# A change to a kernel

A Trainium2 kernel in raw Bass. Each change is traced through the code before it is run; then its result is given, and at the end why.

## The inputs

From the reference program:

~~~python
kernel_name = 'mk_decoder_preln_d2_seqx_r8_137bc7'
~~~

The reference program's inputs, by name, type and shape:

~~~text
x: float32 [2, 256, 128]
ctx_768: float32 [2, 512, 96]
L0_attn_mask: bool [256, 256]
L0_attn_Wq: float32 [128, 128]
L0_attn_Wk: float32 [128, 128]
L0_attn_Wv: float32 [128, 128]
L0_attn_Wout: float32 [128, 128]
L0_xattn_Wq: float32 [128, 512]
L0_xattn_Wk: float32 [96, 512]
L0_xattn_Wv: float32 [96, 512]
L0_xattn_Wout: float32 [512, 128]
L0_xattn_bout: float32 [128]
L0_ffn_g_info: float32 [12, 2, 128]
L0_ffn_W_qkv: float32 [128, 384]
L0_ffn_W_proj: float32 [128, 128]
L0_ffn_b_proj: float32 [128]
L1_attn_Wq: float32 [128, 128]
L1_attn_Wk: float32 [128, 128]
L1_attn_Wv: float32 [128, 128]
L1_attn_Wbeta: float32 [128, 16]
L1_attn_Wg: float32 [128, 128]
L1_attn_Wout: float32 [128, 128]
L1_attn_ln_g: float32 [128]
L1_attn_ln_b: float32 [128]
L1_xattn_Wq: float32 [128, 1024]
L1_xattn_Wk: float32 [96, 1024]
L1_xattn_Wv: float32 [96, 1024]
L1_xattn_Wo: float32 [1024, 128]
L1_xattn_bo: float32 [128]
L1_ffn_W_fc: float32 [512, 128]
L1_ffn_ln_w: float32 [512]
L1_ffn_ln_b: float32 [512]
L1_ffn_W_proj: float32 [128, 512]
~~~

## The kernel

This version passes the check below. Parts that the changes do not touch are left out, as marked.

~~~python
from contextlib import ExitStack
import numpy as np
import concourse.bass as bass
from concourse import mybir
ALU = mybir.AluOpType
ACT = mybir.ActivationFunctionType
AX = mybir.AxisListType.X
AXY = mybir.AxisListType.XY
F32 = mybir.dt.float32
F16 = mybir.dt.float16
P = 128
B = 2
S = 256
T = B * S
NT = T // P
D = 128
SC = 512
DC = 96
NC_T = B * SC // P
REG = 5
H16 = 16
LN_EPS = 1e-5
LN_EXP = "natural_log_exp_and_others"
BIG = 32768.0
C_ID, C_BLK, C_BIAS = 0, 128, 132
NCF = C_BIAS + 4
R_SEL, R_POS, R_NEG = 0, 8 * 128, 9 * 128
NCH = 10 * 128
def constants():
# ... lines 30 to 36 left out
    for j in range(8):
        half[:, R_SEL + j * P:R_SEL + (j + 1) * P] = p[:, None] == (p[None, :] // 8) * 8 + j
    half[0, R_POS:R_POS + P] = p % 32 == 25
    half[0, R_NEG:R_NEG + P] = p % 32 == 26
    return c, half
class Phase:
    def __init__(self, name, heads, dh, layer):
        self.name, self.heads, self.dh, self.layer = name, heads, dh, layer
        self.small = dh == 8
        self.U = heads // (4 if self.small else 2)
        self.scale = dh ** -0.5
PHASES = {ph.name: ph for ph in (
    Phase("attn0", 16, 8, 0), Phase("cross0", 8, 64, 1), Phase("mixer", 16, 8, 2), Phase("cross1", 16, 64, 4))}
def job(kind, ph="", b=0, u=0, i=0):
    return kind, ph, b, u, i
def prepare(name, b, p):
    return job("prep" if PHASES[name].small else "Q", name, b, p)
WITHIN = ("S", "turn", "mask", "M", "PV", "dT", "den", "div", "norm", "put", "prep", "Q")
def attentions(*parts):
    units = [(name, b, u, k0) for name, b, k0 in parts for u in range(PHASES[name].U)]
    steps = {s: [] for s in range(-10, 2 * len(units) + 2)}
    for k, (name, b, u, start) in enumerate(units):
        def put(step, late, kind, i=0):
            steps[max(step, start + late + 2 * u, -10)].append(job(kind, name, b, u, i))
        never = -100
        if PHASES[name].small:
            if u % 2 == 0:
                steps[max(2 * k - 9, start + u, -10)].append(job("prep", name, b, u // 2))
            put(2 * k - 7, 1, "mask")
            put(2 * k - 5, 2, "M", 0)
            put(2 * k - 4, 3, "M", 1)
            put(2 * k - 3, 4, "turn")
        else:
            if u % 2 == 0:
                steps[max(2 * k - 6, start + u, -10)].append(job("Q", name, b, u // 2))
            put(2 * k - 5, 1, "M", 0)
            put(2 * k - 4, 2, "M", 1)
            put(2 * k - 3, 3, "turn")
        for i in range(2):
            put(2 * k + i, never, "S", i)
        if PHASES[name].small:
            for kind, step in (("PV", 2), ("dT", 3), ("div", 3)):
                put(2 * k + step, never, kind)
        else:
            for kind, step, i in (("PV", 1, 0), ("PV", 2, 1), ("den", 3, 0), ("norm", 3, 0)):
                put(2 * k + step, never, kind, i)
    for s, js in steps.items():
        js.sort(key=lambda j: WITHIN.index(j[0]))
        n = sum(WITHIN.index(j[0]) < WITHIN.index("put") for j in js)
        steps[s] = (js[:n], [], js[n:])
    return steps
def place_in(steps, jobs):
    for s, js in jobs.items():
        steps[s][1].extend(js)
def line(steps):
    return [j for s in sorted(steps) for part in steps[s] for j in part]
def norm_jobs(n, b):
    return [job("ln", "", b, n), job("ln2", "", b, n), job("xt", "", b, n)]
def small_tail(name, b):
    return [job("zT", name, b), job("out", name, b)]
def cross_tail(name, b):
    return [job("out", name, b)]
def mixer_front(b):
    return norm_jobs(2, b) + [job("qt", "mixer", b), job("kq", "mixer", b), job("sim", "mixer", b),
                              job("simT", "mixer", b), job("vs", "mixer", b)]
def registers(b):
    return [job(k, "mixer", b) for k in ("qx", "rs", "rt", "rv")]
def delta(b):
    return norm_jobs(3, b) + [job(k, "", b) for k in ("dp", "dg", "dn", "dt")] + \
        [job("sp", "", b, m) for m in range(4)] + [job(k, "", b) for k in ("oT", "dl", "dl2", "yT", "dout")]
def feed(b):
    return norm_jobs(5, b) + [job(k, "", b) for k in ("ff1", "fl", "fl2", "fT", "ff2")]
def schedule():
    a0, x0, f0, y1 = "attn0", "cross0", "mixer", "cross1"
    K0, K1 = ([job("K", n, 0, u) for u in range(PHASES[n].U)] for n in (x0, y1))
    V0, V1 = [job("V", x0, 0, i) for i in range(4)], [job("V", y1, 0, i) for i in range(8)]
    def norm(n, b):
        return [[j] for j in norm_jobs(n, b)]
    one = attentions((a0, 0, -9), (a0, 1, -3), (x0, 0, 12), (x0, 1, 20))
    (ln, ln2, xt), (ln_, ln2_, xt_) = norm(0, 0), norm(0, 1)
    head = ln + ln_ + ln2 + xt + [job("kq", a0, 0)]
    place_in(one, {-8: ln2_, -7: xt_, -4: [job("kq", a0, 1)], -2: [job("vs", a0, 0)], -1: [job("vs", a0, 1)], 0: [job("ctx")]})
    (ln, ln2, xt), (ln_, ln2_, xt_) = norm(1, 0), norm(1, 1)
    (mln, mln2, mxt) = norm(2, 0)
    zT, out = small_tail(a0, 0)
    zT_, out_ = small_tail(a0, 1)
    mix = mixer_front(0)[3:]
    place_in(one, {
        3: [K0[0]], 6: [K0[1]], 8: [K0[2]],
        9: [zT, V0[0]], 10: [out] + ln + [V0[1]], 11: ln2 + [V0[2]] + xt, 12: [K0[3]],
        17: [zT_], 18: [out_] + ln_, 19: ln2_ + [V0[3]] + xt_,
        25: cross_tail(x0, 0) + mln, 26: mln2, 27: mxt, 28: mix[:2], 29: mix[2:3], 31: mix[3:]})
    (ln, ln2, xt) = norm(2, 1)
    qt, kq, sim, simT, vs = mixer_front(1)[3:]
    classes = cross_tail(x0, 1) + ln + V1[0:2] + ln2 + xt + [qt, sim, kq, V1[2], simT, vs, job("cls", f0)] + V1[3:5]
    two = attentions((f0, 0, -9), (f0, 1, -4))
    qx, rs, rt, rv = registers(0)
    qx_, rs_, rt_, rv_ = registers(1)
    (ln, ln2, xt), (ln_, ln2_, xt_), (ln4, ln24, xt4) = norm(3, 0), norm(3, 1), norm(4, 0)
    zT, out = small_tail(f0, 0)
    zT_, out_ = small_tail(f0, 1)
    dp, dg, dn, dt, s0, s1, s2, s3, oT, dl, dl2, yT, dout = delta(0)[3:]
    place_in(two, {
        -9: [V1[5]], -6: K1[0:1], -4: K1[1:2], -2: K1[2:3], -1: K1[3:4],
        1: [qx], 3: [rs], 7: [rt], 9: [rv, zT], 10: [out, qx_] + ln, 11: ln2 + [rs_], 12: xt, 13: [dp], 14: [dg, dn, rt_],
        16: [dt], 17: [s0]})
    ends = [rv_, zT_, s1, K1[4], s2, out_] + ln_ + [V1[6], s3, K1[5], oT, dl] + ln2_ + xt_ + [dl2, K1[6], yT, V1[7], dout] \
        + ln4 + [K1[7]] + ln24 + xt4
    three = attentions((y1, 0, -9), (y1, 1, 11))
    dp, dg, dn, dt, s0, s1, s2, s3, oT, dl, dl2, yT, dout = delta(1)[3:]
    (ln, ln2, xt), (ln_, ln2_, xt_) = norm(4, 1), norm(5, 0)
    ff1, fl, fl2, fT, ff2 = feed(0)[3:]
    tern = [job("tern", i=i) for i in range(2)]
    place_in(three, {
        -6: [dp], -4: [dg, dn], -2: [dt], -1: [s0], 0: [s1], 1: [s2], 2: [s3], 4: [oT], 5: [dl], 6: [dl2],
        7: [yT], 8: [dout] + ln, 9: ln2, 10: xt,
        13: [job("gsum")], 14: [job("tg")], 15: tern[:1], 16: [job("tt")], 18: cross_tail(y1, 0) + ln_, 19: ln2_, 20: xt_,
        21: tern[1:], 22: [job("tt", i=1)], 23: [ff1], 24: [job("bt"), fl], 25: [fl2], 26: [fT], 28: [ff2]})
    return head + line(one) + classes + line(two) + ends + line(three) + cross_tail(y1, 1) + feed(1)
INPUTS = {
    "x": (B, S, D), "ctx": (B, SC, DC),
    "a_Wq": (D, D), "a_Wk": (D, D), "a_Wv": (D, D), "a_Wo": (D, D),
    "c0_Wq": (D, 512), "c0_Wk": (DC, 512), "c0_Wv": (DC, 512), "c0_Wo": (512, D), "c0_bo": (D,),
    "m_g": (12, 2, D), "m_Wqkv": (D, 3 * D), "m_Wo": (D, D), "m_bo": (D,),
    "d_Wq": (D, D), "d_Wk": (D, D), "d_Wv": (D, D), "d_Wbeta": (D, H16), "d_Wg": (D, D), "d_Wo": (D, D),
    "d_lng": (D,), "d_lnb": (D,),
    "c1_Wq": (D, 1024), "c1_Wk": (DC, 1024), "c1_Wv": (DC, 1024), "c1_Wo": (1024, D), "c1_bo": (D,),
    "f_Wfc": (512, D), "f_lnw": (512,), "f_lnb": (512,), "f_Wpj": (D, 512),
}
def decoder(nc, g, cf, ch, out):
    plan = schedule()
    BANKS = {k: n for n, ks in ((2, ("prep", "M", "S", "ctx", "K", "V", "dp", "dt", "sp", "ff1", "fT")),
                                (1, ("xt", "kq", "vs", "turn", "Q", "zT", "out", "qt", "simT", "qx", "rs", "rt", "rv", "dg", "oT",
                                     "yT", "dout", "ff2", "tg", "tt", "bt", "dT"))) for k in ks}
    nth, place, seen, banks, until = {}, {}, {}, {}, {}
    at, count_of, holder = 0, [0] * 6, [None] * 6
    for j in plan:
        seen[j[0]] = seen.get(j[0], 0) + 1
        nth[j] = seen[j[0]]
        n = 1 if j[0] == "PV" and PHASES[j[1]].small else BANKS.get(j[0], 0)
        if n:
            if at + n > 6:
# ... lines 179 to 185 left out
    for kind, name, b, u, i in plan:
# ... lines 187 to 196 left out
    def count(kind, ph="", b=0, u=0, i=0):
        return nth[kind, ph, b, u, i]
    with ExitStack() as ctx:
        def sb(name, shape, dt=F32):
            return ctx.enter_context(nc.sbuf_tensor(name, shape, dt))
        sems = {}
        def sem(name):
            if name not in sems:
                sems[name] = ctx.enter_context(nc.semaphore(name))
            return sems[name]
# ... lines 207 to 220 left out
        spread = sb("spread", [P, 1024])
        spread_k, spread_q = ({part: spread[:, (2 * x + k) * 256:(2 * x + k + 1) * 256].bitcast(F16)
                               for k, part in enumerate("hl")} for x in range(2))
        wo2 = {"cross0": sb("wo_c0", [P, 4, D]), "cross1": spread[:].rearrange("p (u n) -> p u n", u=8)}
        brow = {n: sb("brow_" + n, [1, D]) for n in ("cross0", "mixer", "cross1", "feed")}
# ... lines 226 to 228 left out
        qg, qgsq = sb("qg", [P, D]), sb("qgsq", [P, D])
        x = sb("x", [P, NT, D])
        xn = sb("xn", [P, NT, D])
        xnT = sb("xnT", [P, T])
        stats = sb("stats", [P, NT, 6])
        mv = sb("mv", [P, 8, NT, 2])
        rstd, rt1, rt2 = sb("rstd", [P, 8, NT]), sb("rt1", [P, 8, NT]), sb("rt2", [P, 8, NT])
        ctxT = sb("ctxT", [DC, NC_T * P])
        V = sb("V", [P, NC_T, 1024])
        Khl_a = sb("Khl_a", [P, 2, 4, B * SC], F16)
        Qhl = sb("Qhl", [P, 3, 2, T], F16)
        Pc = sb("Pc", [P, 4, 1024])
        Psum = sb("Psum", [P, 2, 512])
        Zs = sb("Zs", [P, 2, 512])
        mxw = sb("mxw", [P, 2, 2, P])
        negm = sb("negm", [P, 2, S], F16)
        one_row = sb("one_row", [P, P], F16)
        small_kv = sb("small_kv", [P, 4096])
        V8 = small_kv[:, 0:2048].rearrange("p (t h c) -> p t h c", t=NT, h=16)
        KQ = small_kv[:, 2048:4096].bitcast(F16).rearrange("p (x u t) -> p x u t", x=2, u=4)
        Khl_b = small_kv[:].bitcast(F16).rearrange("p (x u t) -> p x u t", x=2, u=4)
        Qm = sb("Qm", [P, 4, 4, S], F16)
        mx8 = sb("mx8", [P, 2, 2, 4])
        mrow = sb("mrow", [4, 2, S], F16)
        Ps = sb("Ps", [P, 4, 1024])
        zn_late = Ps[:].rearrange("p a (u t) -> p (a u) t", u=2)
        mid = sb("mid", [P, 2048])
        hl16 = mid[:, 0:1024].bitcast(F16).rearrange("p (b x t) -> p b x t", b=B, x=2)
        Zc = sb("Zc", [P, 2, S])
        zt = sb("zt", [P, NT, 16, 8])
        zTb = zt[:].rearrange("p (b t) h d -> p b (t h d)", b=B)
        rd8 = sb("rd8", [P, 2, 2, 4])
        gn, n2 = sb("gn", [P, 3, H16]), sb("n2", [P, B, 3, 2 * H16])
        dot, sim = sb("dot", [P, B, 2 * H16]), sb("sim", [P, NT])
        simrow = zTb[0:1, :, :]
        ext = sb("ext", [1, 4])
        cls_q, cls_k = (Psum[0:1, k, :].bitcast(F16).rearrange("p (c b s) -> p c b s", c=2, b=B) for k in range(2))
        qx = sb("qx", [P, B, 4, REG], F16)
        Qx = sb("Qx", [P, B, 4, 32], F16)
        mreg = sb("mreg", [P, B, 3])
        Preg = mid[:, 1024:1536].rearrange("p (b s) -> p b s", b=B)
        PregT = mid[:, 1536:2048].rearrange("p (b k q) -> p b k q", b=B, k=2)
        scratch = sb("scratch", [P, 5120])
        def room(a, n):
            return scratch[:, a:a + n]
# ... lines 274 to 302 left out
        fcT, pjT = mid[:, 1536:1792].bitcast(F16), mid[:, 1792:2048].bitcast(F16)
        def keys(name, part, u):
            return (Khl_a if u < 4 else Khl_b)[:, part, u % 4, :]
        PS = ctx.enter_context(nc.psum_tensor("PS", [P, 6, 512], F32))
        ACC = ctx.enter_context(nc.psum_tensor("ACC", [P, 2, 512], F32))
        def slot(j):
            return PS[:, banks[j][0]:banks[j][0] + banks[j][2], :]
        def freed(j):
            return sem(f"bank_free{banks[j][0]}")
        def after(engine, kind, name="", b=0, u=0, i=0):
            first, n, _ = banks[kind, name, b, u, i]
            engine.wait_ge(sem(f"bank_free{first}"), n)
        def tiles(b):
            return range(2 * b, 2 * b + 2)
        def cols(b):
            return slice(b * S, (b + 1) * S)
        def tok(r):
            return r.rearrange("p (t d) -> p t d", t=2)
# ... lines 321 to 325 left out
            def load(dst, src, name):
                sp.dma_start(dst, src).then_inc(sem(name), 16)
            def bcast(v):
                return v.unsqueeze(0).to_broadcast([P, v.shape[0]])
            def row(v):
                return v.unsqueeze(0)
# ... lines 332 to 385 left out
        def _(pool):
            v = nc.gpsimd
            done = {}
            def alone(ins, name):
                done[name] = done.get(name, 0) + 1
                ins.then_inc(sem(name), 1)
                pool.wait_ge(sem(name), done[name])
# ... lines 393 to 423 left out
            for j in plan:
# ... lines 425 to 427 left out
                elif kind == "dg":
# ... lines 429 to 435 left out
                    for k, w in enumerate((lng, lnb)):
                        v.tensor_tensor(tok(d_gate_w[k]), tok(d_gate[2]),
                                        w[:].unsqueeze(1).to_broadcast([P, 2, D]), ALU.mult).then_inc(sem("gates_set"), 1)
                elif kind == "sp":
                    n = nth[j]
# ... lines 441 to 460 left out
        def _(pe):
            mm, transpose = nc.tensor.matmul, nc.tensor.transpose
            def take(j):
                for first, n in until[j]:
                    pe.wait_ge(sem(f"bank_free{first}"), n)
                return slot(j)
            def turn_tokens(dst, src):
                for t in range(2):
                    last = transpose(dst[:, t * P:(t + 1) * P], src(t), ident)
                return last
            def by_token(dst, w, b, width=P):
                for k, t in enumerate(tiles(b)):
                    last = mm(dst[:, k * width:(k + 1) * width], xnT[:, t * P:(t + 1) * P], w, start=True, stop=True)
                return last
            def maxima(j):
                kind, name, b, u, i = j
                small = PHASES[name].small
                if i == 0:
                    if small:
                        pe.wait_ge(sem("masked"), 4 * count("mask", name, b, u))
                    else:
                        after(pe, "Q", name, b, u // 2)
# ... lines 483 to 495 left out
                last.then_inc(sem("ring"), 1)
            def scores(j):
# ... lines 498 to 505 left out
                        last = mm(dst[:, k, :], KQ[:, 0, u, b * S + k * P:b * S + (k + 1) * P],
                                  Qm[:, c % 4, 2 * i:2 * i + 2, :], start=True, stop=True)
                else:
                    q = Qhl[:, qbuf[name, b, u // 2], :, (u % 2) * S:(u % 2 + 1) * S]
                    for k in range(2):
                        kt = slice(b * SC + (2 * i + k) * P, b * SC + (2 * i + k + 1) * P)
                        for n, (kp, qp) in enumerate(((0, 0), (0, 1), (1, 0))):
                            for e in range(2):
                                r = slice(64 * e, 64 * e + 64)
                                mm(dst[:, e, k * S:(k + 1) * S], keys(name, kp, u)[r, kt], q[r, qp, :],
                                   start=(n == 0 and k == 0), stop=False)
                    if i == 0:
                        after(pe, "turn", name, b, u)
                    for e in range(2):
                        r = slice(64 * e, 64 * e + 64)
                        last = mm(dst[:, e, :], one_row[r, :], negm[r, c % 2, :].unsqueeze(1).to_broadcast([64, 2, S]),
                                  start=False, stop=True)
                last.then_inc(sem("ring"), 1)
            def values(j):
                kind, name, b, u, i = j
                if PHASES[name].small:
                    c = rank[True, name, b, u]
                    after(pe, "S", name, b, u, 0)
                    after(pe, "S", name, b, u, 1)
                    after(pe, "vs", name, b)
                    dst = take(j)
                    for k in range(2):
                        for h in range(4):
                            last = mm(dst[32 * h:32 * h + 32, 0, 0:S], V8[:, 2 * b + k, 4 * u + h, :],
                                      Ps[:, 2 * (c % 2) + h // 2, (2 * k + h % 2) * S:(2 * k + h % 2 + 1) * S],
                                      start=(k == 0), stop=(k == 1), tile_position=(0, 32 * h))
                    last.then_inc(sem("ring"), 1)
                    return
                c = rank[False, name, b, u]
                after(pe, "S", name, b, u, i)
                if i == 0:
                    if c >= 2:
                        pe.wait_ge(sem("norm_done"), count("norm", *halves[False][c - 2]))
                    after(pe, "V", name, 0, 2 * b + 1 if name == "cross0" else 4 * b + 3)
                for k in range(2):
                    kt = 2 * i + k
                    for e in range(2):
                        last = mm(ACC[64 * e:64 * e + 64, c % 2, 0:S], V[:, b * 4 + kt, (2 * u + e) * 64:(2 * u + e + 1) * 64],
                                  Pc[:, 2 * (c % 2) + i, (2 * e + k) * S:(2 * e + k + 1) * S],
                                  start=(kt == 0), stop=(kt == 3), tile_position=(0, 64 * e))
                last.then_inc(sem("pv_cross"), 1)
            for j in plan:
# ... lines 553 to 558 left out
                        pe.wait_ge(sem("one_row_set"), 3)
# ... lines 560 to 562 left out
                elif kind == "turn":
# ... lines 564 to 568 left out
                    if small:
                        turn_tokens(dst[0:4, 0, :], lambda t: mx8[:, c % 2, t, :]).then_inc(sem("ring"), 1)
                    else:
                        turn_tokens(dst[:, 0, :], lambda t: mxw[:, c % 2, t, :]).then_inc(sem("ring"), 1)
                elif kind == "den":
                    c = rank[False, name, b, u]
# ... lines 575 to 579 left out
                elif kind == "dT":
                    c = rank[True, name, b, u]
                    after(pe, "PV", name, b, u)
                    dst = take(j)
                    turn_tokens(dst[:, 0, :], lambda t: Zc[:, c % 2, t * P:(t + 1) * P]).then_inc(sem("ring"), 1)
                elif kind == "xt":
                    if u == 0 and b == 0:
                        pe.wait_ge(sem("cst_in"), 16)
                    pe.wait_ge(sem("xn_done"), count("ln2", "", b, u))
                    dst = take(j)
                    turn_tokens(dst[:, 0, :], lambda t: xn[:, 2 * b + t, :]).then_inc(sem("ring"), 1)
                elif kind == "kq":
                    after(pe, "xt", "", b, PHASES[name].layer)
# ... lines 593 to 600 left out
                    mm(dst[:, 0, S:2 * S], wq, xnT[:, cols(b)], start=True, stop=True).then_inc(sem("ring"), 1)
# ... lines 602 to 617 left out
                    last.then_inc(sem("ring"), 1)
# ... lines 619 to 622 left out
                        .then_inc(sem("ring"), 1)
# ... lines 624 to 629 left out
                    last.then_inc(sem("ring"), 1)
# ... lines 631 to 637 left out
                    last.then_inc(sem("ring"), 1)
# ... lines 639 to 646 left out
                    last.then_inc(sem("ring"), 1)
# ... lines 648 to 654 left out
                    last.then_inc(sem("ring"), 1)
# ... lines 656 to 661 left out
                        .then_inc(sem("ring"), 1)
# ... lines 663 to 671 left out
                    last.then_inc(sem("ring"), 1)
                elif kind == "out":
                    pe.wait_ge(sem("norm_done"), count("norm", name, b, last_unit[name]))
                    pe.wait_ge(sem("wo0_in" if name == "cross0" else "wo1_in"), 32)
                    dst = take(j)
# ... lines 677 to 682 left out
                    last.then_inc(sem("ring"), 1)
# ... lines 684 to 687 left out
                    by_token(dst[:, 0, :], wqkv[:, 0:D], b).then_inc(sem("ring"), 1)
# ... lines 689 to 693 left out
                    last.then_inc(sem("ring"), 1)
# ... lines 695 to 702 left out
                    last.then_inc(sem("ring"), 1)
# ... lines 704 to 710 left out
                    last.then_inc(sem("ring"), 1)
                elif kind == "rt":
                    pe.wait_ge(sem("reg_done"), b + 1)
                    dst = take(j)
                    turn_tokens(dst[:, 0, :], lambda t: Preg[:, b, t * P:(t + 1) * P]).then_inc(sem("ring"), 1)
                elif kind == "rv":
                    after(pe, "rt", name, b)
# ... lines 718 to 724 left out
                    last.then_inc(sem("ring"), 1)
# ... lines 726 to 732 left out
                    by_token(dst[:, 1, S:S + 2 * H16], wbeta[:], b, H16).then_inc(sem("ring"), 1)
# ... lines 734 to 741 left out
                    last.then_inc(sem("ring"), 1)
# ... lines 743 to 752 left out
                    last.then_inc(sem("ring"), 1)
                elif kind == "oT":
                    pe.wait_ge(sem("d_sum"), b + 1)
                    dst = take(j)
                    turn_tokens(dst[:, 0, :], lambda t: d_acc[:, t * P:(t + 1) * P]).then_inc(sem("ring"), 1)
                elif kind == "yT":
                    pe.wait_ge(sem("d_y"), b + 1)
                    dst = take(j)
                    turn_tokens(dst[:, 0, :], lambda t: d_otok[:, t, :]).then_inc(sem("ring"), 1)
                elif kind == "dout":
                    after(pe, "yT", "", b)
# ... lines 764 to 767 left out
                    last.then_inc(sem("ring"), 1)
# ... lines 769 to 773 left out
                    transpose(dst[:, 0, 8:16], lnrows[:], ident[0:8, 0:8]).then_inc(sem("ring"), 1)
# ... lines 775 to 779 left out
                    last.then_inc(sem("ring"), 1)
# ... lines 781 to 788 left out
                    last.then_inc(sem("ring"), 1)
# ... lines 790 to 797 left out
                    last.then_inc(sem("ring"), 1)
# ... lines 799 to 804 left out
                    last.then_inc(sem("ring"), 1)
# ... lines 806 to 818 left out
                    last.then_inc(sem("ring"), 1)
        @block.scalar
        def _(act):
            A = nc.scalar.activation
            chain = [0]
            def then(ins):
                chain[0] += 1
                ins.then_inc(sem("act_step"), 1)
                act.wait_ge(sem("act_step"), chain[0])
            def arrived(j):
                act.wait_ge(sem("ring"), place[j] + 1)
                return slot(j)
            def inverse_root(k, b):
                t = slice(2 * b, 2 * b + 2)
                then(A(rt1[:, k, t], rt2[:, k, t], ACT.Ln))
                return A(rstd[:, k, t], rt1[:, k, t], ACT.Exp, scale=-0.5)
            nc.scalar.preload_act_table_set(LN_EXP)
            for j in plan:
                kind, name, b, u, i = j
                if kind == "S":
# ... lines 839 to 841 left out
                    if i == 0 and c >= 2:
                        if small:
                            after(act, "PV", *halves[True][c - 2])
                        else:
                            act.wait_ge(sem("pv_cross"), count("PV", *halves[False][c - 2], 1))
                            act.wait_ge(sem("sums_done"), 3 * (c - 1))
                    to = (Ps if small else Pc)[:, 2 * (c % 2) + i, :]
                    e = A(to, src.rearrange("p a c -> p (a c)"), ACT.Exp, scale=PHASES[name].scale)
                    e.then_inc(freed(j), 1)
                elif kind == "turn":
                    small = PHASES[name].small
                    c = rank[small, name, b, u]
                    src = arrived(j)
                    if small:
                        if c >= 2:
                            act.wait_ge(sem(f"rows{c % 2}"), 64 * (c // 2))
                        A(mrow[:, c % 2, :], src[0:4, 0, 0:S], ACT.Identity).then_inc(freed(j), 1)
                    else:
                        A(negm[:, c % 2, :], src[:, 0, 0:S], ACT.Identity, scale=-1.0).then_inc(freed(j), 1)
                elif kind == "PV" and PHASES[name].small:
                    c = rank[True, name, b, u]
                    src = arrived(j)
                    A(Zc[:, c % 2, :], src[:, 0, 0:S], ACT.Identity).then_inc(freed(j), 1)
                elif kind == "den":
                    c = rank[False, name, b, u]
                    act.wait_ge(sem("den_ready"), nth[j])
                    if c >= 2:
                        act.wait_ge(sem("norm_done"), count("norm", *halves[False][c - 2]))
                    then(A(Zs[:, c % 2, 0:S], ACC[:, c % 2, S:2 * S], ACT.Ln))
                    A(Zs[:, c % 2, S:2 * S], Zs[:, c % 2, 0:S], ACT.Exp, scale=-1.0).then_inc(sem("inv_done"), 1)
                elif kind == "ln":
                    act.wait_ge(sem("var_done"), nth[j])
                    inverse_root(u, b).then_inc(sem("root_done"), 1)
                elif kind == "xt":
                    src = arrived(j)
                    if u == 5:
                        A(x5[:, 0, cols(b)], src[:, 0, 0:S], ACT.Identity).then_inc(sem("x5_high"), 1)
                    else:
                        A(xnT[:, cols(b)], src[:, 0, 0:S], ACT.Identity).then_inc(freed(j), 1)
                elif kind == "kq":
                    src = arrived(j)
                    A(hl16[:, b, 0, :], src[:, 0, :], ACT.Identity).then_inc(sem("kq_high"), 1)
                elif kind == "prep":
                    src = arrived(j)
                    A(KQ[:, :, 2 * u:2 * u + 2, cols(b)], src.rearrange("p x (u t) -> p x u t", u=2), ACT.Identity,
# ... lines 887 to 897 left out
                elif kind == "K":
                    src = arrived(j)
                    A(keys(name, 0, u), src.rearrange("p a c -> p (a c)"), ACT.Identity).then_inc(sem("k_high"), 1)
                elif kind == "V":
                    src = arrived(j)
                    to = V[:, 2 * u:2 * u + 2, 0:512] if name == "cross0" else V[:, u, :].rearrange("p (a c) -> p a c", a=2)
                    A(to, src, ACT.Identity).then_inc(freed(j), 1)
                elif kind == "Q":
                    src = arrived(j)
                    A(Qhl[:, qbuf[name, b, u], 0, :], src[:, 0, :], ACT.Identity).then_inc(sem("q_high"), 1)
                elif kind == "zT":
                    src = arrived(j)
                    A(zTb[:, b, :], src[:, 0, 0:S], ACT.Identity).then_inc(freed(j), 1)
                elif kind == "qt":
                    src = arrived(j)
                    A(qsq[b], src[:, 0, 0:S], ACT.Square).then_inc(sem("q_squared"), 1)
                elif kind == "sim":
                    act.wait_ge(sem("norms2"), b + 1)
                    then(A(n2[:, b, 1, :], n2[:, b, 0, :], ACT.Ln))
                    A(n2[:, b, 1, :], n2[:, b, 1, :], ACT.Exp, scale=-0.5).then_inc(sem("norms_root"), 1)
                    if b == 0:
                        then(A(gn[:, 1, :], gn[:, 0, :], ACT.Ln))
                        A(gn[:, 1, :], gn[:, 1, :], ACT.Exp, scale=-0.5).then_inc(sem("norms_root"), 1)
                elif kind == "simT":
                    src = arrived(j)
                    A(simrow[:, b, :], src[0:1, 0, 0:S], ACT.Identity).then_inc(freed(j), 1)
                elif kind == "qx":
                    src = arrived(j)
# ... lines 926 to 936 left out
                elif kind == "dp":
# ... lines 938 to 941 left out
                    A(d_sq, src[:, 0, :], ACT.Square).then_inc(freed(j), 1)
                    A(beta[:], d_raw[:, 768:800], ACT.Exp, scale=-1.0).then_inc(sem("d_ebeta"), 1)
                elif kind == "dg":
                    src = arrived(j)
                    if b == 1:
                        act.wait_ge(sem("gates_set"), 2)
                    A(d_gate[0], src[:, 0, 0:S], ACT.Identity).then_inc(sem("act_side"), 1)
                    then(A(d_gate[1], src[:, 0, 0:S], ACT.Exp, scale=-1.0))
                    then(A(d_gate[1], d_gate[1], ACT.Ln, bias=1.0))
                    A(d_gate[1], d_gate[1], ACT.Exp, scale=-1.0).then_inc(freed(j), 1)
                elif kind == "dn":
                    act.wait_ge(sem("d_n2"), b + 1)
                    then(A(kqn[:, 1, :], kqn[:, 0, :], ACT.Ln, scale=65536.0))
                    A(kqn[:, 1, :], kqn[:, 1, :], ACT.Exp, scale=-0.5).then_inc(sem("d_root"), 1)
                elif kind == "dt":
                    src = arrived(j)
                    A(d_hl[:, 0, :], src[:, 0, :], ACT.Identity).then_inc(sem("act_side"), 1)
                    A(d_kbvT, src[:, 1, :], ACT.Identity).then_inc(sem("d_high"), 1)
                elif kind == "sp":
                    n = nth[j]
# ... lines 962 to 970 left out
                    act.wait_ge(sem("d_kk"), n)
                    A(d_kkv[:, 0:2 * S], d_kkv[:, 0:2 * S], ACT.Identity, bias=1.0).then_inc(sem("d_decay"), 1)
                elif kind == "oT":
                    src = arrived(j)
# ... lines 975 to 979 left out
                elif kind == "yT":
                    src = arrived(j)
                    act.wait_ge(sem("gates_set"), 2 * b + 2)
                    A(d_gate[2], src[:, 0, 0:S], ACT.Identity).then_inc(freed(j), 1)
                elif kind == "tt":
                    src = arrived(j)
                    if i == 0:
                        A(fcT, src[:, 0, :], ACT.Identity).then_inc(freed(j), 1)
                    else:
                        after(act, "tg")
                        A(pjT, src[:, 0, :], ACT.Identity).then_inc(sem("pjT_done"), 1)
                        for a in range(4):
                            last = A(pjw[:, a * P:(a + 1) * P], src[:, 0, a * P:(a + 1) * P], ACT.Identity,
                                     scale=lnw4[:, a:a + 1])
                        last.then_inc(freed(j), 1)
                        after(act, *j)
                        A(pjwh[:, 0, :], pjw, ACT.Identity).then_inc(sem("pjw_high"), 1)
                elif kind == "bt":
                    src = arrived(j)
                    A(brow["feed"][:], src[0:1, 0, 0:P], ACT.Identity).then_inc(freed(j), 1)
                elif kind == "ff1":
                    src = arrived(j)
# ... lines 1002 to 1009 left out
                elif kind == "fT":
                    src = arrived(j)
                    A(hT[b][:, 0, :], src.rearrange("p a c -> p (a c)"), ACT.Identity).then_inc(sem("hT_high"), 1)
        @block.vector
        def _(dve):
            v = nc.vector
            chain = [0]
            def then(ins):
                chain[0] += 1
                ins.then_inc(sem("dve_step"), 1)
                dve.wait_ge(sem("dve_step"), chain[0])
            def arrived(j):
                dve.wait_ge(sem("ring"), place[j] + 1)
                return slot(j)
            def variance(k, b, src, name):
                for t in range(2):
                    last = v.bn_stats(stats[:, 2 * b + t, :], src(t))
                then(last)
                for t in range(2):
                    last = v.bn_aggr(mv[:, k, 2 * b + t, :], stats[:, 2 * b + t, :])
                then(last)
                t = slice(2 * b, 2 * b + 2)
                v.tensor_scalar(rt2[:, k, t], mv[:, k, t, 1], LN_EPS, None, ALU.add).then_inc(sem(name), 1)
            def refine(k, b):
                t = slice(2 * b, 2 * b + 2)
                then(v.tensor_tensor(rt1[:, k, t], rstd[:, k, t], rstd[:, k, t], ALU.mult))
                then(v.scalar_tensor_tensor(rt1[:, k, t], rt1[:, k, t], -0.5, rt2[:, k, t], ALU.mult, ALU.mult))
                then(v.scalar_tensor_tensor(rstd[:, k, t], rt1[:, k, t], 1.5, rstd[:, k, t], ALU.add, ALU.mult))
            def scaled(k, b, to, src):
                for t in range(2):
                    n = 2 * b + t
                    last = v.tensor_scalar(to(t), src(t), mv[:, k, n, 0:1], rstd[:, k, n:n + 1], ALU.subtract, ALU.mult)
                return last
            def residual(j, op):
                b = j[2]
                src = arrived(j)
                xs = x[:, 2 * b:2 * b + 2, :]
                v.tensor_tensor(xs, xs, tok(src[:, 0, 0:S]), op).then_inc(freed(j), 1)
            for j in plan:
# ... lines 1049 to 1072 left out
                elif kind == "norm":
                    c = rank[False, name, b, u]
                    dst, t, r = zn[name][:, u, cols(b)], Zs[:, c % 2, 0:S], Zs[:, c % 2, S:2 * S]
                    dve.wait_ge(sem("inv_done"), count("den", name, b, u))
                    v.tensor_tensor(t, ACC[:, c % 2, S:2 * S], r, ALU.mult).then_inc(sem("dve_side"), 1)
                    then(v.tensor_tensor(dst, ACC[:, c % 2, 0:S], r, ALU.mult))
                    v.scalar_tensor_tensor(dst, t, 2.0, dst, ALU.subtract, ALU.mult).then_inc(sem("norm_done"), 1)
                elif kind == "ln":
                    if u == 0:
                        dve.wait_ge(sem(f"x_in{b}"), 16)
                    variance(u, b, lambda t: x[:, 2 * b + t, :], "var_done")
                elif kind == "ln2":
                    dve.wait_ge(sem("root_done"), count("ln", "", b, u))
                    refine(u, b)
                    scaled(u, b, lambda t: xn[:, 2 * b + t, :], lambda t: x[:, 2 * b + t, :]).then_inc(sem("xn_done"), 1)
                elif kind == "xt" and u == 5:
                    src = arrived(j)
                    dve.wait_ge(sem("x5_high"), b + 1)
                    v.tensor_tensor(x5[:, 1, cols(b)], src[:, 0, 0:S], x5[:, 0, cols(b)], ALU.subtract)\
                        .then_inc(freed(j), 1)
                elif kind == "kq":
                    src = arrived(j)
                    dve.wait_ge(sem("kq_high"), nth[j])
                    v.tensor_tensor(hl16[:, b, 1, :], src[:, 0, :], hl16[:, b, 0, :], ALU.subtract)\
                        .then_inc(freed(j), 1)
                elif kind == "mask":
                    c = rank[True, name, b, u]
                    after(dve, "prep", name, b, u // 2)
                    if c >= 4:
                        dve.wait_ge(sem("ring"), place["S", *halves[True][c - 4], 1] + 1)
                    for h in range(4):
                        v.tensor_scalar(Qm[:, c % 4, h, :], KQ[:, 1, u, cols(b)],
                                        cst[:, C_BLK + h:C_BLK + h + 1], None, ALU.mult).then_inc(sem("masked"), 1)
                elif kind == "K":
                    src = arrived(j)
                    dve.wait_ge(sem("k_high"), nth[j])
                    v.tensor_tensor(keys(name, 1, u), src.rearrange("p a c -> p (a c)"), keys(name, 0, u), ALU.subtract)\
                        .then_inc(freed(j), 1)
                elif kind == "Q":
                    src = arrived(j)
                    dve.wait_ge(sem("q_high"), nth[j])
                    q = Qhl[:, qbuf[name, b, u], :, :]
                    v.tensor_tensor(q[:, 1, :], src[:, 0, :], q[:, 0, :], ALU.subtract)\
                        .then_inc(freed(j), 1)
                elif kind == "out":
                    if name == "attn0":
                        then(v.tensor_tensor(xs, xs, xn[:, 2 * b:2 * b + 2, :], ALU.add))
                    residual(j, ALU.add if PHASES[name].small else ALU.subtract)
                    after(dve, *j)
                elif kind == "qt":
                    src = arrived(j)
                    dve.wait_ge(sem("q_squared"), b + 1)
                    dve.wait_ge(sem("qg_in"), 16)
                    if b == 0:
                        then(v.tensor_tensor(qgsq[:], qg[:], qg[:], ALU.mult))
                        v.tensor_reduce(gn[:, 0, :], qgsq[:].rearrange("p (h d) -> p h d", d=8), AX, ALU.add)\
                            .then_inc(sem("dve_side"), 1)
                    v.tensor_reduce(n2[:, b, 0, :], qsq[b].rearrange("p (a d) -> p a d", d=8), AX, ALU.add)\
                        .then_inc(sem("norms2"), 1)
                    ins = v.tensor_tensor(tok(qdot[b]), tok(src[:, 0, 0:S]), qg[:].unsqueeze(1).to_broadcast([P, 2, D]),
                                          ALU.mult)
                    ins.then_inc(freed(j), 1)
                    after(dve, *j)
                    v.tensor_reduce(dot[:, b, :], qdot[b].rearrange("p (a d) -> p a d", d=8), AX, ALU.add)\
                        .then_inc(sem("dve_side"), 1)
                elif kind == "sim":
                    dve.wait_ge(sem("norms_root"), 2 if b == 0 else 3)
                    for n, r in ((n2[:, b, :, :], None), (gn[:], None))[0:2 if b == 0 else 1]:
# ... lines 1141 to 1191 left out
                elif kind == "dn":
# ... lines 1193 to 1195 left out
                    then(v.tensor_reduce(kqn[:, 0, :], heads(d_sq), AX, ALU.add))
                    v.tensor_scalar(kqn[:, 0, :], kqn[:, 0, :], 1e-24, None, ALU.max).then_inc(sem("d_n2"), 1)
                    dve.wait_ge(sem("d_ebeta"), b + 1)
                    then(v.tensor_scalar(beta[:], beta[:], 1.0, None, ALU.add))
# ... lines 1200 to 1271 left out
                elif kind == "fl2":
                    dve.wait_ge(sem("h_rstd"), b + 1)
                    refine(7, b)
                    scaled(7, b, lambda t: hb[b][:, t, :], lambda t: hb[b][:, t, :]).then_inc(sem("h_norm"), 1)
                elif kind == "fT":
                    src = arrived(j)
# ... lines 1278 to 1282 left out
NAMES = {
# ... lines 1284 to 1294 left out
def kernel(**inputs):
# ... lines 1296 to 1301 left out
    for name in INPUTS:
        a = _np.ascontiguousarray(inputs[NAMES[name]])
        arrays[f"in_{name}_dram"] = a
        aps[name] = nc.dram_tensor(f"in_{name}_dram", a.shape, _mybir.dt.from_np(a.dtype), kind="ExternalInput").ap()
    consts = []
    for name, a in zip(("const32", "const16"), constants()):
        arrays[f"in_{name}_dram"] = a
        consts.append(nc.dram_tensor(f"in_{name}_dram", a.shape, _mybir.dt.from_np(a.dtype), kind="ExternalInput").ap())
    out = nc.dram_tensor("out_0_dram", (B, S, D), _mybir.dt.float32, kind="ExternalOutput").ap()
# ... lines 1311 to 1314 left out
~~~

## The check

Each version is built for the chip and then run in the instruction-level simulator with its race detector on. The run must end, and the outputs must be finite and agree with the reference within bounds. A version can fail by a data race, a semaphore race, a deadlock, NaN or inf, wrong values, a read of memory that it has not written, or a refusal by the build. The simulator fills memory that was never written with NaN and refuses most reads of bytes that still belong to an earlier tile.

## Change 1, to the kernel above

~~~diff
--- before.py
+++ after.py
@@ -51,45 +51,42 @@
     return kind, ph, b, u, i
 def prepare(name, b, p):
     return job("prep" if PHASES[name].small else "Q", name, b, p)
-WITHIN = ("S", "turn", "mask", "M", "PV", "dT", "den", "div", "norm", "put", "prep", "Q")
+WITHIN = ("turn", "S", "div", "norm", "mask", "V", "K", "Q", "prep", "M", "K2", "Q2", "PV", "dT", "den")
 def attentions(*parts):
-    units = [(name, b, u, k0) for name, b, k0 in parts for u in range(PHASES[name].U)]
-    steps = {s: [] for s in range(-10, 2 * len(units) + 2)}
-    for k, (name, b, u, start) in enumerate(units):
-        def put(step, late, kind, i=0):
-            steps[max(step, start + late + 2 * u, -10)].append(job(kind, name, b, u, i))
-        never = -100
+    units = [(name, b, u, start, late) for name, b, start, late in parts for u in range(PHASES[name].U)]
+    steps = {s: [] for s in range(-10, 2 * len(units) + parts[-1][3] + 3)}
+    for k, (name, b, u, start, late) in enumerate(units):
+        s = 2 * k + late
+        def put(step, kind, i=0, first=None):
+            if first is not None:
+                step = max(step, start + first + 2 * u, -10)
+            steps[step].append(job(kind, name, b, u // 2 if kind in ("Q", "Q2", "prep") else u, i))
         if PHASES[name].small:
             if u % 2 == 0:
-                steps[max(2 * k - 9, start + u, -10)].append(job("prep", name, b, u // 2))
-            put(2 * k - 7, 1, "mask")
-            put(2 * k - 5, 2, "M", 0)
-            put(2 * k - 4, 3, "M", 1)
-            put(2 * k - 3, 4, "turn")
+                steps[max(s - 9, start + u, -10)].append(job("prep", name, b, u // 2))
+            put(s - 7, "mask", 0, 1)
+            put(s - 5, "M", 0, 2)
+            put(s - 4, "M", 1, 3)
+            put(s - 3, "turn", 0, 4)
+            for step, kind, i in ((0, "S", 0), (1, "S", 1), (2, "PV", 0), (3, "dT", 0), (4, "div", 0)):
+                put(s + step, kind, i)
         else:
             if u % 2 == 0:
-                steps[max(2 * k - 6, start + u, -10)].append(job("Q", name, b, u // 2))
-            put(2 * k - 5, 1, "M", 0)
-            put(2 * k - 4, 2, "M", 1)
-            put(2 * k - 3, 3, "turn")
-        for i in range(2):
-            put(2 * k + i, never, "S", i)
-        if PHASES[name].small:
-            for kind, step in (("PV", 2), ("dT", 3), ("div", 3)):
-                put(2 * k + step, never, kind)
-        else:
-            for kind, step, i in (("PV", 1, 0), ("PV", 2, 1), ("den", 3, 0), ("norm", 3, 0)):
-                put(2 * k + step, never, kind, i)
-    for s, js in steps.items():
-        js.sort(key=lambda j: WITHIN.index(j[0]))
-        n = sum(WITHIN.index(j[0]) < WITHIN.index("put") for j in js)
-        steps[s] = (js[:n], [], js[n:])
+                put(s - 8, "Q", 0, 0)
+                put(s - 8, "Q2", 0, 0)
+            put(s - 5, "M", 0, 1)
+            put(s - 4, "M", 1, 2)
+            put(s - 3, "turn", 0, 3)
+            for step, kind, i in ((0, "S", 0), (1, "S", 1), (1, "PV", 0), (2, "PV", 1), (3, "den", 0), (4, "norm", 0)):
+                put(s + step, kind, i)
     return steps
 def place_in(steps, jobs):
     for s, js in jobs.items():
-        steps[s][1].extend(js)
+        steps[s] += js
 def line(steps):
-    return [j for s in sorted(steps) for part in steps[s] for j in part]
+    def within(j):
+        return WITHIN.index(j[0]) if j[0] in WITHIN else len(WITHIN)
+    return [j for s in sorted(steps) for j in sorted(steps[s], key=within)]
 def norm_jobs(n, b):
     return [job("ln", "", b, n), job("ln2", "", b, n), job("xt", "", b, n)]
 def small_tail(name, b):
@@ -108,28 +105,27 @@
     return norm_jobs(5, b) + [job(k, "", b) for k in ("ff1", "fl", "fl2", "fT", "ff2")]
 def schedule():
     a0, x0, f0, y1 = "attn0", "cross0", "mixer", "cross1"
-    K0, K1 = ([job("K", n, 0, u) for u in range(PHASES[n].U)] for n in (x0, y1))
-    V0, V1 = [job("V", x0, 0, i) for i in range(4)], [job("V", y1, 0, i) for i in range(8)]
+    K0, K1 = ([[job("K", n, 0, u), job("K2", n, 0, u)] for u in range(PHASES[n].U)] for n in (x0, y1))
+    V0, V1 = [[job("V", x0, 0, i)] for i in range(4)], [[job("V", y1, 0, i)] for i in range(8)]
     def norm(n, b):
         return [[j] for j in norm_jobs(n, b)]
-    one = attentions((a0, 0, -9), (a0, 1, -3), (x0, 0, 12), (x0, 1, 20))
+    one = attentions((a0, 0, -9, 0), (a0, 1, -3, 0), (x0, 0, 14, 2), (x0, 1, 22, 2))
     (ln, ln2, xt), (ln_, ln2_, xt_) = norm(0, 0), norm(0, 1)
     head = ln + ln_ + ln2 + xt + [job("kq", a0, 0)]
     place_in(one, {-8: ln2_, -7: xt_, -4: [job("kq", a0, 1)], -2: [job("vs", a0, 0)], -1: [job("vs", a0, 1)], 0: [job("ctx")]})
     (ln, ln2, xt), (ln_, ln2_, xt_) = norm(1, 0), norm(1, 1)
-    (mln, mln2, mxt) = norm(2, 0)
+    mln, mln2, mxt = norm(2, 0)
     zT, out = small_tail(a0, 0)
     zT_, out_ = small_tail(a0, 1)
-    mix = mixer_front(0)[3:]
+    qt, kq, sim, simT, vs = mixer_front(0)[3:]
     place_in(one, {
-        3: [K0[0]], 6: [K0[1]], 8: [K0[2]],
-        9: [zT, V0[0]], 10: [out] + ln + [V0[1]], 11: ln2 + [V0[2]] + xt, 12: [K0[3]],
-        17: [zT_], 18: [out_] + ln_, 19: ln2_ + [V0[3]] + xt_,
-        25: cross_tail(x0, 0) + mln, 26: mln2, 27: mxt, 28: mix[:2], 29: mix[2:3], 31: mix[3:]})
-    (ln, ln2, xt) = norm(2, 1)
+        3: K0[0], 6: K0[1], 8: K0[2], 10: [zT], 11: [out] + ln + V0[0], 12: ln2 + V0[1] + K0[3], 13: xt + V0[2],
+        18: [zT_], 19: [out_] + ln_ + V0[3], 20: ln2_, 21: xt_,
+        29: cross_tail(x0, 0) + mln, 30: mln2, 31: mxt, 32: [qt, sim], 33: [kq], 34: [vs], 35: [simT]})
+    ln, ln2, xt = norm(2, 1)
     qt, kq, sim, simT, vs = mixer_front(1)[3:]
-    classes = cross_tail(x0, 1) + ln + V1[0:2] + ln2 + xt + [qt, sim, kq, V1[2], simT, vs, job("cls", f0)] + V1[3:5]
-    two = attentions((f0, 0, -9), (f0, 1, -4))
+    classes = V1[0] + cross_tail(x0, 1) + ln + V1[1] + V1[2] + ln2 + xt + [qt, sim, kq, vs] + V1[3] + [simT, job("cls", f0)]
+    two = attentions((f0, 0, -9, 0), (f0, 1, -4, 0))
     qx, rs, rt, rv = registers(0)
     qx_, rs_, rt_, rv_ = registers(1)
     (ln, ln2, xt), (ln_, ln2_, xt_), (ln4, ln24, xt4) = norm(3, 0), norm(3, 1), norm(4, 0)
@@ -137,21 +133,20 @@
     zT_, out_ = small_tail(f0, 1)
     dp, dg, dn, dt, s0, s1, s2, s3, oT, dl, dl2, yT, dout = delta(0)[3:]
     place_in(two, {
-        -9: [V1[5]], -6: K1[0:1], -4: K1[1:2], -2: K1[2:3], -1: K1[3:4],
-        1: [qx], 3: [rs], 7: [rt], 9: [rv, zT], 10: [out, qx_] + ln, 11: ln2 + [rs_], 12: xt, 13: [dp], 14: [dg, dn, rt_],
-        16: [dt], 17: [s0]})
-    ends = [rv_, zT_, s1, K1[4], s2, out_] + ln_ + [V1[6], s3, K1[5], oT, dl] + ln2_ + xt_ + [dl2, K1[6], yT, V1[7], dout] \
-        + ln4 + [K1[7]] + ln24 + xt4
-    three = attentions((y1, 0, -9), (y1, 1, 11))
+        -8: V1[4], 1: [qx], 3: [rs], 7: [rt], 10: [rv] + K1[0], 11: [zT, qx_], 12: [out, rs_] + ln + K1[1], 13: ln2 + V1[5], 14: xt,
+        15: [dp, rt_] + K1[2], 16: [dg, dn] + K1[3], 18: [dt]})
+    ends = [rv_] + [s0] + K1[4] + [zT_, s1] + V1[6] + [out_] + ln_ + [s2] + K1[5] + [s3] + ln2_ + V1[7] + xt_ + [oT, dl] + K1[6] \
+        + [dl2, yT] + K1[7] + [dout] + ln4 + ln24 + xt4
+    three = attentions((y1, 0, -9, 0), (y1, 1, 13, 2))
     dp, dg, dn, dt, s0, s1, s2, s3, oT, dl, dl2, yT, dout = delta(1)[3:]
     (ln, ln2, xt), (ln_, ln2_, xt_) = norm(4, 1), norm(5, 0)
     ff1, fl, fl2, fT, ff2 = feed(0)[3:]
     tern = [job("tern", i=i) for i in range(2)]
     place_in(three, {
-        -6: [dp], -4: [dg, dn], -2: [dt], -1: [s0], 0: [s1], 1: [s2], 2: [s3], 4: [oT], 5: [dl], 6: [dl2],
-        7: [yT], 8: [dout] + ln, 9: ln2, 10: xt,
-        13: [job("gsum")], 14: [job("tg")], 15: tern[:1], 16: [job("tt")], 18: cross_tail(y1, 0) + ln_, 19: ln2_, 20: xt_,
-        21: tern[1:], 22: [job("tt", i=1)], 23: [ff1], 24: [job("bt"), fl], 25: [fl2], 26: [fT], 28: [ff2]})
+        -9: [dp], -8: [dg, dn], -5: [dt], -4: [s0], -2: [s1], 0: [s2], 2: [s3], 4: [oT], 5: [dl], 6: [dl2],
+        8: [yT], 9: [dout], 10: ln, 11: ln2, 12: xt,
+        14: [job("gsum")], 16: [job("tg")], 17: tern[:1], 20: cross_tail(y1, 0) + ln_ + [job("tt")], 21: ln2_, 22: xt_ + tern[1:],
+        24: [ff1, job("tt", i=1)], 25: [fl], 26: [fl2], 27: [fT], 28: [job("bt")], 29: [ff2]})
     return head + line(one) + classes + line(two) + ends + line(three) + cross_tail(y1, 1) + feed(1)
 INPUTS = {
     "x": (B, S, D), "ctx": (B, SC, DC),
@@ -1103,17 +1098,19 @@
                     for h in range(4):
                         v.tensor_scalar(Qm[:, c % 4, h, :], KQ[:, 1, u, cols(b)],
                                         cst[:, C_BLK + h:C_BLK + h + 1], None, ALU.mult).then_inc(sem("masked"), 1)
-                elif kind == "K":
-                    src = arrived(j)
-                    dve.wait_ge(sem("k_high"), nth[j])
+                elif kind == "K2":
+                    k = job("K", name, b, u)
+                    src = arrived(k)
+                    dve.wait_ge(sem("k_high"), nth[k])
                     v.tensor_tensor(keys(name, 1, u), src.rearrange("p a c -> p (a c)"), keys(name, 0, u), ALU.subtract)\
-                        .then_inc(freed(j), 1)
-                elif kind == "Q":
-                    src = arrived(j)
-                    dve.wait_ge(sem("q_high"), nth[j])
+                        .then_inc(freed(k), 1)
+                elif kind == "Q2":
+                    k = job("Q", name, b, u)
+                    src = arrived(k)
+                    dve.wait_ge(sem("q_high"), nth[k])
                     q = Qhl[:, qbuf[name, b, u], :, :]
                     v.tensor_tensor(q[:, 1, :], src[:, 0, :], q[:, 0, :], ALU.subtract)\
-                        .then_inc(freed(j), 1)
+                        .then_inc(freed(k), 1)
                 elif kind == "out":
                     if name == "attn0":
                         then(v.tensor_tensor(xs, xs, xn[:, 2 * b:2 * b + 2, :], ALU.add))
~~~

### Trace

1. Hunks in the diff's order, no judgement.
- `WITHIN` is reordered. `"turn"` now sorts before `"S"`, `"K2"`/`"Q2"` sort after `"M"`, and unlisted jobs come last.
- `attentions` takes a fourth value, `late`, with `s = 2*k + late`. `Q` moves to `s - 8`, `div` and `norm` move to `s + 4`, and the step range grows. Buffers involved: Qhl, negm, mrow, Zc, Zs, ACC.
- `place_in` and `line` sort whole steps.
- `schedule` splits K into K/K2 and moves K, V, mixer, delta and feed jobs. This touches the PS ring, Khl_a/Khl_b and V.
- In the vector block, the low halves of K and Q run under `K2`/`Q2`, waiting on `ring`, `k_high`, `q_high` and incrementing the bank's free semaphore.

2. Do all steps and names exist? For `one` there are 16 units and `parts[-1][3]` is 2, so the range reaches 36. The last unit has s = 32 and norm at 36. For `two` there are 8 units, the range reaches 18, and the last div is at 14 + 4 = 18. `three` also ends at 36. K2 and Q2 use no bank, because `BANKS.get` gives 0, and they look up `job("K", ...)` and `job("Q", ...)`, which are planned. No key is missing.

3. Can K hold banks past a wrap? K's bank is released only in K2, and M lies between them. The Vector engine meets M before K2, so an M placed on K's bank would deadlock. The riskiest step is 3 of `one`, with K, prep and M, 2 + 2 + 2 banks. The wrap lines are partly left out; the visible test is `if at + n > 6`, taken here as a restart at 0. Next free bank by hand:
- Head: xt, kq → 2.
- Step -9: prep → 4. Step -7: xt → 5.
- Step -5: prep wraps to 0-1, M 2-3. Step -4: M 4-5, kq 0.
- Step -3: turn 1, M 2-3. Step -2: M 4-5, vs 0.
- Step -1: turn 1, prep 2-3, M 4-5, vs 0.
- Step 0: S 1-2, M 3-4, ctx 0-1.
- Step 1: turn 2, S 3-4, M 0-1. Step 2: S 2-3, M 4-5, PV 0.
- Step 3: turn 1, S 2-3, K 4-5, prep 0-1, M 2-3, then K2, then dT on 4.

M does not meet K's banks, and dT follows K2. At step 6, K is 2-3 and M 4-5. At step 8, K is 3-4 and M 0-1. Later steps with K have no prep. No cycle here.

4. Are div and norm late enough to block anyone? dT is one bank at s+3. At s+4 at most a turn and an S precede div, three banks. Zc is rewritten by PV(c), which ACT starts after `ring`, and PE ran dT(c-2) before that. zT in `one` is at step 10; div of unit 3 (s = 6) is also at 10 and sorts first. `values` for a large unit waits for norm(c-2) at step s, while PV(c,0) is at s+1. Cross0's b=0 tail is at 29, after norm at 28; cross1's is at 20, after 18. These waits all refer to earlier plan entries.

5. Qhl has three slots; the lines that fill `qbuf` are left out. Taking them as a rotation, Q number n in the steady part of cross1 is at 4n-8, and the last S on the slot's earlier content is at 4n-9. ACT takes that S's `ring` count first, so it writes after PE has read. Q2 waits for `q_high`. That spacing holds.

6. Next, the moved pair turn and S on large units. Writer, on ACT: `A(negm[:, c % 2, :], src[:, 0, 0:S], ACT.Identity, scale=-1.0)`. Its only wait is `arrived(j)`, the ring count of its own turn. Reader, on PE: `one_row[r, :], negm[r, c % 2, :]` in both S(c,0) and S(c,1). PE waits `after(pe, "turn", ...)` only at i == 0, for its own unit's turn. negm has two slots, so turn(c+2) rewrites the slot of unit c. Can turn(c+2) run ahead of S(c,1)?

7. Cross0 first: `(x0, 0, 14, 2)`. Unit 0 has s = 18, S at 18 and 19, turn at max(15, 17) = 17. Unit 2 has s = 22, turn at max(19, 14+3+4) = 21. That is after step 19. For b=1 unit 0, s = 26 and turn is at 25; two units earlier has s = 22 and S1 at 23. ACT has consumed S(c,1) from the ring before the overwrite. Cross0 stays ordered.

8. Cross1, b=0: `(y1, 0, -9, 0)`. Unit 0 has s = 0, turn at max(-3, -6) = -3, S0 at 0, S1 at 1. Unit 2 has s = 4, turn at max(1, -9+3+4 = -2) = 1. Both turn(u=2) and S(u=0, i=1) are in step 1, and the new `WITHIN` puts `"turn"` first. Eight cross0 units precede, so (with rank counting large units in plan order) the ranks are c = 8 and c = 10, both slot 0. A middle trip: unit 3 S1 at 7, unit 5 with s = 10 has turn at max(7, 4) = 7, again the same slot. At the last such pair, units 5 and 7: S1 at 11, turn at 11.

9. Does any wait still order them? PE issues turn(u2), then S(u0, 1). The transpose increments `ring`; ACT sees `place + 1` for turn and writes negm slot 0. ACT's earlier entries reach only S(u0, 0). S(u0, 1) has a later ring place, so no count ACT has taken covers its matmul. In the other direction PE passed turn(u0) long ago and, at i = 1, skips the wait: `if i == 0: after(pe, "turn", ...)`. PE's bank waits in `take` concern PS reuse; even if one happened to cover the turn's bank, PE would then read unit 2's maxima for unit 0's scores, which is also wrong. In the old order `"S"` came first, so ACT's exp of S(u0, 1) waited for its ring count before the negm write. The reorder removed that.

10. The small units have the same collision of steps, but there `mrow` is guarded by `rows{c % 2}` with `64 * (c // 2)`. The rows are copied into separate buffers, and Qm has four slots with the mask waiting on S(c-4, 1). The printed lines close that case.

11. Remaining moves. K1[4] in `ends` writes Khl_b over V8 and KQ. It follows rv_ and the last small S and PV, and ACT's ring wait covers those PE reads. V1[0] follows the last cross0 PV at step 34. PV(c,1) precedes den(c), as before, in the ACC banks. No second fault is seen in printed lines; constants, kernel, maxima, most of sums and the head of scores are left out.

12. Weighing: the negm conflict follows from plan order and happens on every run of cross1 b=0, from step 1 of `three`. ACT's write and PE's read of the same SBUF bytes have no ordering wait. Wrong scores could also follow, but the unordered access comes first under a race detector. The bank arithmetic of step 3 points to no earlier deadlock. The forecast is a data race on `negm`.

Verdict before the run: it fails with a data race (chance of passing: 6 in 100).

### Result

The version failed with a data race.

~~~text
RaceCondition: Single-core race (core 0)
WRITE(negm) without proper synchronization with prior op READ(negm) which is PE instruction #1227, but this WRITE is only synchronized with PE instructions through #1214.
Prior Instruction I-2419 :  PE Matmult out=[dt.float32@PS_set:[[3072, 128], [1, 512]]] in=[dt.float16@negm_set:[[512, 64], [0, 2], [1, 256]], dt.float16@one_row_set:[[128, 64], [1, 128]]] start_tensor_calc=False stop_tensor_calc=True tile_size=(64, 128) tile_position=(0, 0) 
Current Instruction I-4101 : ACT Activation wait:S[ring]>=257 out=[dt.float16@negm_set:[[512, 128], [1, 256]]] in=[dt.float32@PS_set+2048:[[3072, 128], [1, 256]], 0, -1, 0] func=ActivationFunctionType.Identity  update:S[bank_free4]++1
~~~

## Trying a fix

Steps 8 and 9 found this fault. The message's WRITE is the ACT `turn` copy, waiting for ring 257 and covered through PE #1214. Its READ, PE #1227, is the `one_row`/`negm` matmul of `S` at i = 1 two units earlier. ACT needs that score's own ring count.

~~~diff
--- before.py
+++ after.py
@@ -853,4 +853,6 @@
                         A(mrow[:, c % 2, :], src[0:4, 0, 0:S], ACT.Identity).then_inc(freed(j), 1)
                     else:
+                        if c >= 2:
+                            act.wait_ge(sem("ring"), place["S", *halves[False][c - 2], 1] + 1)
                         A(negm[:, c % 2, :], src[:, 0, 0:S], ACT.Identity, scale=-1.0).then_inc(freed(j), 1)
                 elif kind == "PV" and PHASES[name].small:
~~~

The added ring count is posted by the last matmul reading the old `negm` slot, so the write follows both scores. The new risk is a deadlock: ACT now waits for a score planned just after the turn. That score takes other banks than the turn and needs only its own unit's earlier turn, so PE should reach it. Plan and bank layout stay unchanged. A second fault in left-out delta or feed lines, reached later, remains the larger risk. Chance of passing: 77 in 100.

The patched version passed the check.

The run confirms that the race is gone and the check passes; no chip ran the patched version. The wait cures the fault. It holds ACT's `negm` copy back until the earlier score has read the slot. `"S"` before `"turn"` in `WITHIN` would also order this write after that read, but that plan was not run with this change. "needs only its own unit's earlier turn" is false: at i = 1 that wait is skipped, and `take(j)` waits for bank releases. For the pair in the message the bank claim holds: the turn is on bank 4 and the score's output starts at bank 0. For the other pairs it rests on left-out wrap lines.

## Why change 1 failed

A slot may be rewritten only by a write that is ordered after its last reader; when the two are on different engines, that takes a semaphore wait, direct or through a chain of earlier waits. The Trainium skill's architecture page says engines run in parallel and synchronize only through semaphores. Before the change `"S"` sorted first, so ACT's Exp had taken that score's ring count before the `negm` write. On a chip, the second `S` could subtract another unit's maxima (not run).

The trace in hindsight. The forecast was right, and steps 8 and 9 decided it. The message confirms the slot, the engines and the two kinds of instruction; it names no unit. Step 3 assumed the wrap to bank 0, and steps 5 and 8 the slot and rank rotations, from lines left out; the slot 0 in the message agrees with rank 10, as it would with any even rank. Step 10 says too much where it lets the printed lines close the case of `mrow`: the lines that copy its rows and raise `rows{c % 2}` are left out. As to the deadlock doubt of step 3, the patched version keeps that plan order and its run ended.

To carry over. When jobs are re-sorted, check for each buffer of n slots whether the write for unit c+n is still ordered after the last reader of unit c, by a wait of its own or by one that its engine takes earlier, since the old order may have been the only thing supplying the wait.
